# A change to a kernel

A Trainium2 kernel in raw Bass. Each change is traced through the code before it is run; then its result is given, and at the end why.

## The inputs

From the reference program:

~~~python
kernel_name = 'mk_vit_tower_d1_tok_img256_r4_719273'
~~~

The reference program's inputs, by name, type and shape:

~~~text
x: float32 [64, 1, 84, 84]
L0_tok_W: float32 [7, 64]
L0_tok_b: float32 [64]
L0_attn_Q: float32 [8, 32, 64]
L0_attn_K: float32 [8, 32, 64]
L0_attn_VO: float32 [8, 64, 64]
L0_ffn_gamma: float32 [64]
L0_ffn_beta: float32 [64]
L0_ffn_Wr: float32 [64, 8]
L0_ffn_br: float32 [8]
L0_ffn_W1: float32 [8, 64, 128]
L0_ffn_b1: float32 [8, 128]
L0_ffn_W2: float32 [8, 128, 64]
L0_ffn_b2: float32 [8, 64]
~~~

## The kernel

This version passes the check below. Parts that the changes do not touch are left out, as marked.

~~~python
import concourse.bass as bass
from concourse import mybir
from contextlib import ExitStack
F32 = mybir.dt.float32
F32R = mybir.dt.float32r
BF16 = mybir.dt.bfloat16
ALU = mybir.AluOpType
ACT = mybir.ActivationFunctionType
AX = mybir.AxisListType
IMGS, PX, T, D = 64, 84, 64, 64
GRID = 8
HEADS, R = 8, 32
EXPERTS, HID = 8, 128
HALVES, PAIRS = 2, 16
NPAIR = HALVES * PAIRS
GP = 4
GCOL = GP * 2 * T
NG = NPAIR // GP
TOK = IMGS * T
MAPS = 7
FROWS = 64
QCOL = 512
NQ = TOK // (2 * QCOL)
EPS = 1e-5
BIG = -3.0e38
MAGIC = 0x5F3759DF
I32 = mybir.dt.int32
BUSY = (0, 0, 0)
X_BANKS = (0, 1, 2, 3, 5, 6, 7, 5)
def vit_block(nc, x, tok_w, tok_b, wq, wk, wvo, gamma, beta, wr, br, w1, b1, w2, b2,
              ops_c, square_c, pick_c, out):
    ctx = ExitStack()
    with ctx:
        def sb(name, shape, dt=F32):
            return ctx.enter_context(nc.sbuf_tensor(name, shape, dt))
        def sem(name):
            return ctx.enter_context(nc.semaphore(name))
        early = sb("early", [128, IMGS * 2 * PX])
        img = early[0:PX // 2, :].rearrange("r (b s w) -> r b s w", b=IMGS, s=2)
        hid = early[:, 0:4 * QCOL].rearrange("p (b c) -> p b c", b=4)
# ... lines 41 to 77 left out
        gam = sb("gam", [128, 1])
        bet = sb("bet", [128, 1])
        q_s = sb("q_s", [R, HEADS, D])
        k_s = sb("k_s", [R, HEADS, 2, D])
        qk1 = sb("qk1", [128, HEADS * D], F32R)
        qk2 = sb("qk2", [128, HEADS * D], F32R)
        vo = sb("vo", [128, 4, D])
        sc = sb("sc", [128, 2, 512])
        ex = sb("ex", [128, 2, 512])
        pT = sb("pT", [128, 2, 512])
        vv = sb("vv", [128, 2, 2, 4, D])
        mx = sb("mx", [128, 2, HEADS])
        sm = sb("sm", [128, 2, HEADS])
        rs = sb("rs", [128, 2, HEADS])
        oT = sb("oT", [128, NPAIR * T])
        w1_s = sb("w1_s", [128, EXPERTS * HID])
        w1a = sb("w1a", [128, EXPERTS * HID], F32R)
        w1b = sb("w1b", [128, EXPERTS * HID], F32R)
        b1_s = sb("b1_s", [HID, EXPERTS])
        b1f = sb("b1f", [HID, EXPERTS])
        w2_s = sb("w2_s", [HID, EXPERTS, D])
        b2_s = sb("b2_s", [24, D])
        b2r = sb("b2r", [24, D])
        b2p = sb("b2p", [24, 3, D], BF16)
        wr_s = sb("wr_s", [128, EXPERTS])
        wrab = sb("wrab", [128, 2 * EXPERTS], F32R)
        br_s = sb("br_s", [128, EXPERTS])
# ... lines 105 to 119 left out
        banks = ctx.enter_context(nc.psum_tensor("banks", [128, 8, 512], F32))
        ps = [banks[:, b, :] for b in range(8)]
        VPB, TB, OB, SIDE = ps[4], ps[5], ps[6], ps[7]
        YB = ps[6]
        ld_x = [sem(f"ld_x{c}") for c in range(4)]
        ld_row, ld_con, ld_tok, ld_att, ld_ffn, ld_ffp = (sem(n) for n in ("ld_row", "ld_con", "ld_tok", "ld_att", "ld_ffn", "ld_ffp"))
        busy_sb = sem("busy_sb")
        zeroed, consts, wtok_sb, wprep, bias_mm, bias_sb = (sem(n) for n in ("zeroed", "consts", "wtok_sb", "wprep", "bias_mm", "bias_sb"))
        t0_mm, t0_act, t0_dve, t1_mm, t1_act, t1_dve = (sem(n) for n in ("t0_mm", "t0_act", "t0_dve", "t1_mm", "t1_act", "t1_dve"))
        ft_mm, ft_sb, mean_mm, h_mm, h_sb = (sem(n) for n in ("ft_mm", "ft_sb", "mean_mm", "h_mm", "h_sb"))
        qk_mm, qk_half, qk_sb = sem("qk_mm"), sem("qk_half"), sem("qk_sb")
        dve_step = sem("dve_step")
        centred, squared, normed, part1, part2 = (sem(n) for n in ("centred", "squared", "normed", "part1", "part2"))
# ... lines 133 to 137 left out
        side_mm, side_free = sem("side_mm"), sem("side_free")
        join_mm, join_sb, mean_sb, lg_sb, pool_step = (sem(n) for n in ("join_mm", "join_sb", "mean_sb", "lg_sb", "pool_step"))
        rstd_sb, gates_mm, gates_sb = sem("rstd_sb"), sem("gates_mm"), sem("gates_sb")
        lead_v, lead_t, gate_sp = sem("lead_v"), sem("lead_t"), sem("gate_sp")
# ... lines 142 to 144 left out
        def halfs(t, f):
            return t[:, 2 * f:2 * f + 2].rearrange("p k a j e -> p (k a j) e")
        def centre(engine, f):
            c = slice(16 * f, 16 * f + 16)
            return engine.tensor_tensor(halfs(xc, f), halfs(h, f), mean[:, c].unsqueeze(2).to_broadcast([128, 16, D]), ALU.subtract)
        def apply(engine, f):
            c = slice(16 * f, 16 * f + 16)
            return engine.tensor_tensor(halfs(sq, f), halfs(xc, f), rstd[:, c].unsqueeze(2).to_broadcast([128, 16, D]), ALU.mult)
        def second_part(engine, f):
            c = slice(16 * f, 16 * f + 16)
            return engine.tensor_tensor(x12[:, c, 1, :], halfs(sq, f), x12[:, c, 0, :], ALU.subtract)
        def gates(engine, link, f):
            up = lambda ap: ap.unsqueeze(2).to_broadcast([128, 16, EXPERTS])
            engine.wait_ge(lead_t, f + 1)
            engine.tensor_scalar(g1[:, :], lead[:, 1, :], 0.5, 0.5, ALU.mult, ALU.add)
            link(engine.tensor_scalar(g2[:, :], lead[:, 1, :], -0.5, 0.5, ALU.mult, ALU.add))
            engine.tensor_tensor(oh1[:, :, :], oh1[:, :, :], up(g1[:, :]), ALU.mult)
            link(engine.tensor_tensor(oh2[:, :, :], oh2[:, :, :], up(g2[:, :]), ALU.mult))
            link(engine.tensor_tensor(oh1[:, :, :], oh1[:, :, :], oh2[:, :, :], ALU.add))
            link(engine.tensor_copy(gp[:, :, 0, :], oh1[:, :, :]))
            link(engine.tensor_tensor(oh2[:, :, :], oh1[:, :, :], gp[:, :, 0, :], ALU.subtract))
            link(engine.tensor_copy(gp[:, :, 1, :], oh2[:, :, :]))
            engine.tensor_tensor(gp[:, :, 2, :], oh2[:, :, :], gp[:, :, 1, :], ALU.subtract).then_inc(gate_sp, 1)
        def attention(slot, side):
            with slot.engine.Fori(0, NG // 4) as i:
                for q in range(2):
                    for p in range(GP):
                        slot(i * 2 + q, q, p, i * (2 * GP) + (q * GP + p), 2)
            for g in range(NG // 2, NG):
                for p in range(GP):
                    slot(g, g % 2, p, g * GP + p, min(2, NG - 1 - g))
                    side(0, (g - NG // 2) * GP + p)
        def feed_forward(step, side, before_loop=lambda: None):
            for k in range(NQ // 2):
                step(k, lambda n: side(1, 8 * k + n))
            before_loop()
            with step.engine.Fori(NQ // 2, NQ) as k:
                step(k, lambda n: None)
        def on(engine):
            def mark(f):
                f.engine = engine
                return f
            return mark
        @block.sync
        def _(sp):
            xv = x.rearrange("b c (r s) w -> r (b c) (s w)", s=2)
            for c in range(4):
                for f in range(HALVES):
                    b = 32 * f + 8 * c
                    sp.dma_start(img[:, b:b + 8, :, :].rearrange("r b s w -> r b (s w)"), xv[:, b:b + 8, :]).then_inc(ld_x[c], 16)
            sp.dma_start(w1_s[0:D, :].rearrange("d (n k) -> d n k", k=HID), w1.rearrange("n d k -> d n k")).then_inc(ld_ffn, 16)
            sp.dma_start(w1_s[D:128, :].rearrange("d (n k) -> d n k", k=HID), w1.rearrange("n d k -> d n k")).then_inc(ld_ffn, 16)
            sp.dma_start(w2_s[:, :, :], w2.rearrange("n k d -> k n d")).then_inc(ld_ffn, 16)
            sp.dma_start(pick_f[:, :, :], pick_c).then_inc(ld_ffn, 16)
            ov = out.rearrange("(f m a) (i q j) e -> f q a m i (j e)", f=HALVES, a=2, i=GRID, q=2)
            for k in range(NQ):
# ... lines 201 to 205 left out
        def _(pool):
            pool.memset(wrep[:, :], 0.0).then_inc(zeroed, 1)
            pool.wait_ge(zeroed, 1)
            for f in range(HALVES):
                pool.dma_start(wrep[64 * f:64 * f + MAPS * GRID, :], tok_w.unsqueeze(1).to_broadcast([MAPS, GRID, D])).then_inc(ld_tok, 16)
                pool.dma_start(wrep[64 * f + MAPS * GRID:64 * f + MAPS * GRID + 1, :], tok_b.rearrange("(a e) -> a e", a=1)).then_inc(ld_tok, 16)
            for f in range(2):
                c = slice(64 * f, 64 * f + 64)
                pool.dma_start(gam[c, :], gamma.rearrange("(e a) -> e a", a=1)).then_inc(ld_ffp, 16)
                pool.dma_start(bet[c, :], beta.rearrange("(e a) -> e a", a=1)).then_inc(ld_ffp, 16)
                pool.dma_start(wr_s[c, :], wr).then_inc(ld_ffp, 16)
            pool.dma_start(br_s[:, :], br.rearrange("(a e) -> a e", a=1).to_broadcast([128, EXPERTS])).then_inc(ld_ffp, 16)
            for c in range(3):
                pool.dma_start(b2_s[8 * c:8 * c + 8, :], b2).then_inc(ld_ffp, 16)
            with nc.allow_non_contiguous_dma(reason="4 KB of biases, hidden unit on partitions"):
                pool.dma_start(b1_s[:, :], b1.rearrange("n k -> k n")).then_inc(ld_ffp, 16)
            steps = [0]
            def link(ins):
                steps[0] += 1
                ins.then_inc(pool_step, 1)
                pool.wait_ge(pool_step, steps[0])
            pool.wait_ge(ld_ffn, 16 * 4)
            pool.tensor_copy(pick[:, :, :], pick_f[:, :, :]).then_inc(wprep, 1)
            pool.wait_ge(ld_ffp, 16 * 11)
            link(pool.tensor_copy(b2p[:, 0, :], b2_s[:, :]))
            link(pool.tensor_tensor(b2r[:, :], b2_s[:, :], b2p[:, 0, :], ALU.subtract))
            link(pool.tensor_copy(b2p[:, 1, :], b2r[:, :]))
            pool.tensor_tensor(b2p[:, 2, :], b2r[:, :], b2p[:, 1, :], ALU.subtract).then_inc(wprep, 1)
            pool.wait_ge(mean_sb, 1)
            pool.wait_ge(h_sb, 2)
            centre(pool, 1).then_inc(centred, 1)
            def norm(n, b):
                pool.wait_ge(r_done, n + 1)
                pool.tensor_tensor(
                    pn[:, b, :].rearrange("p (q o u) -> p o q u", o=2, u=T),
                    ex[:, b, :].rearrange("p (o q u) -> p o q u", o=2, u=T),
                    rs[:, b, :].rearrange("p (o q) -> p o q", o=2).unsqueeze(3).to_broadcast([128, 2, 4, T]),
                    ALU.mult).then_inc(p_norm, 1)
            norm(0, 0)
            @on(pool)
            def slot(g, gb, p, n, left):
                if p < GP - 1 or left >= 1:
                    norm(n + 1, (p + 1) % 2)
            attention(slot, lambda f, step: None)
            pool.wait_ge(mean_sb, 3)
            centre(pool, 1).then_inc(centred, 1)
            pool.wait_ge(rstd_sb, 1)
# ... lines 253 to 257 left out
        def _(act):
            act.dma_start(ops[:, :], ops_c).then_inc(ld_row, 16)
            act.dma_start(square[:, :], square_c).then_inc(ld_con, 16)
            act.dma_start(q_s[:, :, :], wq.rearrange("h r d -> r h d")).then_inc(ld_att, 16)
            for c in range(2):
                act.dma_start(k_s[:, :, c, :], wk.rearrange("h r d -> r h d")).then_inc(ld_att, 16)
            for o in range(2):
                act.dma_start(vo[64 * o:64 * o + 64, :, :], wvo.rearrange("(q o) d e -> o d q e", o=2)[o]).then_inc(ld_att, 16)
            for c in (1, 3):
                act.wait_ge(t0_mm, c + 1)
                act.activation(t0[:, 4 * c:4 * c + 4, :].rearrange("p m w -> p (m w)"), ps[c][:, 0:4 * PX], ACT.Copy).then_inc(t0_act, 1)
            for c in (1, 3):
                act.wait_ge(t1_mm, c + 1)
                act.activation(t1[:, :, 4 * c:4 * c + 4, :].rearrange("w r m i -> w m r i"),
                               ps[4 + c][0:PX, :].rearrange("w (m r i) -> w m r i", m=4, i=GRID), ACT.Copy).then_inc(t1_act, 1)
            act.wait_ge(qk_mm, 1)
            act.activation(qk1[:, :], ps[1][:, :], ACT.Copy, scale=1.0 / 8.0).then_inc(qk_half, 1)
            def residual(f):
                for a in range(2):
                    act.wait_ge(h_mm, 2 * f + a + 1)
                    if f == 0:
                        act.wait_ge(centred, a + 1)
                    act.activation(h[:, 2 * f:2 * f + 2, a, :, :], ps[2 + 2 * f + a][:, :].rearrange("p (q j e) -> p q j e", q=2, e=D),
                                   ACT.Copy).then_inc(h_sb, 1)
            def squares(f, count):
                act.wait_ge(centred, count)
                act.activation(halfs(sq, f), halfs(xc, f), ACT.Square).then_inc(squared, 1)
            def first_part(f, count):
                act.wait_ge(normed, count)
                act.activation(x12[:, 16 * f:16 * f + 16, 0, :].bitcast(F32R), halfs(sq, f), ACT.Copy).then_inc(part1, 1)
            def xt_out(c):
                act.wait_ge(xt_mm, c + 1)
                f, q, a = c // 4, (c // 2) % 2, c % 2
                act.activation(
                    xT[:, :].rearrange("p (f m a j i) -> p f a j m i", f=2, m=PAIRS, a=2, i=GRID)[:, f, a, 4 * q:4 * q + 4],
                    ps[X_BANKS[c]][:, :].rearrange("p (j m i) -> p j m i", j=4, i=GRID), ACT.Copy).then_inc(xt_act, 1)
            squares(0, 2)
            residual(1)
            residual(0)
            squares(1, 3)
            first_part(0, 1)
            xt_out(1)
            xt_out(3)
            def x_twice(g, gb):
                act.wait_ge(x_mm, g + 1)
                act.activation(xd[:, gb, :], SIDE[:, :], ACT.Copy).then_inc(x_sb, 1)
            def prep(k, gb, q, bank=VPB):
                act.wait_ge(prep_mm, k + 1)
                act.activation(gq[:, gb, q, :], bank[:, :], ACT.Copy).then_inc(prep_sb, 1)
            def exps(n, b):
                act.wait_ge(s_sub, n + 1)
                act.activation(ex[:, b, :], sc[:, b, :], ACT.Exp).then_inc(e_done, 1)
            def values(n, b):
                act.wait_ge(v_mm, n + 1)
                act.activation(vv[:, b].rearrange("p a q e -> p (a q e)"), VPB[:, :], ACT.Copy).then_inc(v_sb, 1)
            x_twice(0, 0)
            for k in range(6):
                if k == 3:
                    first_part(1, 2)
                prep(k, k // 4, k % 4, (VPB, ps[2])[k % 2])
            exps(0, 0)
            xt_out(5)
            xt_out(7)
            values(0, 0)
            exps(1, 1)
            @on(act)
            def slot(g, gb, p, n, left):
                act.wait_ge(t_mm, n + 1)
                act.activation(pT[:, p % 2, :], TB[:, :], ACT.Copy).then_inc(t_sb, 1)
                if p == 0 and left >= 1:
                    x_twice(g + 1, 1 - gb)
                if p < GP - 1 or left >= 1:
                    values(n + 1, (p + 1) % 2)
                if p < 2 and left >= 1:
                    prep(n + 6, 1 - gb, p + 2)
                if p >= 2 and left >= 2:
                    prep(n + 6, gb, p - 2)
                if p < 2 or left >= 1:
                    exps(n + 2, p % 2)
                if p == GP - 1:
                    act.wait_ge(o_mm, g + 1)
                    act.activation(
                        oT[:, :].rearrange("p (j c) -> p j c", j=GRID)[:, :, bass.ds(g * (GP * GRID), GP * GRID)].rearrange("p j (m i) -> p j m i", i=GRID),
                        OB[:, 0:GP * T].rearrange("p (m j i) -> p j m i", m=GP, j=GRID), ACT.Copy).then_inc(o_sb, 1)
            def input_out(f, c):
                act.wait_ge(side_mm, 6 * f + 1 + c)
                act.activation(xfT[:, f * 2048 + c * 512:f * 2048 + c * 512 + 512], SIDE[:, :], ACT.Copy).then_inc(side_free, 1)
            def lead_out(f):
                act.wait_ge(lead_v, f + 1)
                act.activation(lead[:, 1, :], lead[:, 0, :], ACT.Tanh, scale=0.5).then_inc(lead_t, 1)
            def gates_out(f):
                act.wait_ge(side_mm, 6 * f + 6)
                act.activation(gT[:, f * 2048:f * 2048 + 1024], SIDE[0:24, :].bitcast(BF16), ACT.Copy).then_inc(side_free, 1)
            def side(f, step):
                if step == (3, 1)[f]:
                    squares(f, 4 + f)
                if step == (6, 5)[f]:
                    first_part(f, 3 + f)
                first = (8, 7)[f]
                if first <= step < first + 4:
                    input_out(f, step - first)
                if step == 13:
                    lead_out(f)
            attention(slot, side)
            @on(act)
            def step(k, side):
                for n in range(EXPERTS):
                    for a in range(2):
                        b = 2 * (n % 2) + a
                        act.wait_ge(u_mm, k * 16 + (2 * n + a + 1))
                        act.activation(hid[:, b, :], ps[b][:, :], ACT.Gelu, bias=b1f[:, n:n + 1]).then_inc(hid_sb, 1)
                    side(n)
                act.wait_ge(y_mm, k * 8 + 8)
                act.activation(yT[:, :], YB[:, :], ACT.Copy).then_inc(y_sb, 1)
            gates_out(0)
            feed_forward(step, side, lambda: gates_out(1))
        @block.vector
        def _(dve):
            steps = [0]
            def link(ins):
                steps[0] += 1
                ins.then_inc(dve_step, 1)
                dve.wait_ge(dve_step, steps[0])
            def rsqrt(y, v, half_v, t, first, last):
                if first == 0:
                    dve.tensor_scalar(half_v, v, -0.5, None, ALU.mult)
                    link(dve.tensor_scalar(y.bitcast(I32), v.bitcast(I32), 1, None, ALU.logical_shift_right))
                    link(dve.tensor_scalar(y.bitcast(I32), y.bitcast(I32), -1.0, float(MAGIC), ALU.mult, ALU.add))
                for _ in range(first, last):
                    link(dve.tensor_tensor(t, y, y, ALU.mult))
                    link(dve.tensor_tensor(t, t, half_v, ALU.mult))
                    link(dve.scalar_tensor_tensor(y, t, 1.5, y, op0=ALU.add, op1=ALU.mult))
            def weights(part):
                if part == 0:
                    dve.wait_ge(ld_ffn, 16 * 4)
                    dve.wait_ge(ld_ffp, 16 * 11)
                    link(dve.tensor_scalar(w1a[:, :], w1_s[:, :], gam[:, :], None, ALU.mult))
                    dve.scalar_tensor_tensor(w1b[:, :], w1_s[:, :], gam[:, :], w1a[:, :].bitcast(F32),
                                             op0=ALU.mult, op1=ALU.subtract).then_inc(wprep, 1)
                    link(dve.tensor_scalar(wrab[:, 0:EXPERTS], wr_s[:, :], gam[:, :], None, ALU.mult))
                    dve.scalar_tensor_tensor(wrab[:, EXPERTS:2 * EXPERTS], wr_s[:, :], gam[:, :], wrab[:, 0:EXPERTS].bitcast(F32),
                                             op0=ALU.mult, op1=ALU.subtract).then_inc(wprep, 1)
                if part == 1:
                    dve.wait_ge(bias_mm, 1)
                    dve.tensor_tensor(b1f[:, :], b1_s[:, :], ps[7][:, 128:136], ALU.add).then_inc(bias_sb, 1)
                    dve.tensor_tensor(brf[:, :], br_s[:, :], ps[7][:, 136:144], ALU.add).then_inc(bias_sb, 1)
            dve.memset(busy[:, :], 1.0).then_inc(busy_sb, 1)
            dve.wait_ge(ld_con, 16)
            dve.tensor_copy(identb[:, :], ident[:, :]).then_inc(consts, 1)
            dve.tensor_copy(fold[:, :], fold_f[:, :]).then_inc(consts, 1)
            dve.wait_ge(ld_tok, 64)
            link(dve.reduce_sum(wavg[:, :], wrep[:, :], axis=AX.X))
            link(dve.tensor_scalar(wavg[:, :], wavg[:, :], 1.0 / D, None, ALU.mult))
            dve.tensor_scalar(wmean[:, :], mask[:, :], wavg[:, :], None, ALU.mult).then_inc(wtok_sb, 1)
            dve.tensor_tensor(wtok[:, :, :], wrep[:, :].unsqueeze(1).to_broadcast([128, GRID, D]),
                              mask[:, :].unsqueeze(2).to_broadcast([128, GRID, D]), ALU.mult).then_inc(wtok_sb, 1)
            for c in (0, 2):
                dve.wait_ge(t0_mm, c + 1)
                dve.tensor_copy(t0[:, 4 * c:4 * c + 4, :].rearrange("p m w -> p (m w)"), ps[c][:, 0:4 * PX]).then_inc(t0_dve, 1)
            for c in (0, 2):
                dve.wait_ge(t1_mm, c + 1)
                dve.tensor_copy(t1[:, :, 4 * c:4 * c + 4, :].rearrange("w r m i -> w m r i"),
                                ps[4 + c][0:PX, :].rearrange("w (m r i) -> w m r i", m=4, i=GRID)).then_inc(t1_dve, 1)
            dve.wait_ge(ft_mm, 1)
            dve.tensor_scalar(feat[:, :], ps[0][:, 0:256], one[:, :], None, ALU.add).then_inc(ft_sb, 1)
            dve.wait_ge(qk_half, 1)
            dve.scalar_tensor_tensor(qk2[:, :], ps[1][:, :], 1.0 / 8.0, qk1[:, :].bitcast(F32),
                                     op0=ALU.mult, op1=ALU.subtract).then_inc(qk_sb, 1)
            dve.wait_ge(mean_mm, 1)
            link(dve.tensor_copy(mean[:, :].rearrange("p (f q a j) -> p f q a j", f=2, q=2, a=2)[:, 0],
                                 ps[0][:, 0:16].rearrange("p (a q j) -> p q a j", a=2, q=2)))
            link(dve.tensor_copy(mean[:, :].rearrange("p (f q a j) -> p f q a j", f=2, q=2, a=2)[:, 1],
                                 ps[6][:, 0:16].rearrange("p (a q j) -> p q a j", a=2, q=2)))
            dve.sem_inc(mean_sb, 1)
            for a in range(2):
                    dve.wait_ge(h_mm, a + 1)
                    for q in range(2):
                        k = q
                        ins = dve.tensor_tensor(
                            xc[:, k, a, :, :], ps[2 + a][:, 256 * q:256 * q + 256].rearrange("p (j e) -> p j e", j=4),
                            mean[:, 8 * k + 4 * a:8 * k + 4 * a + 4].unsqueeze(2).to_broadcast([128, 4, D]), ALU.subtract)
                    ins.then_inc(centred, 1)
            def scale(f, count, one_eps, eps):
                c = slice(16 * f, 16 * f + 16)
                dve.wait_ge(squared, count)
                link(dve.reduce_sum(var[:, c], halfs(sq, f), axis=AX.X))
                link(dve.tensor_scalar(var[:, c], var[:, c], one_eps / D, eps, ALU.mult, ALU.add))
            def newton(f, first=0, last=3):
                c = slice(16 * f, 16 * f + 16)
                rsqrt(rstd[:, c], var[:, c], hvar[:, c], tmp[:, c], first, last)
            def xt_out(c):
                dve.wait_ge(xt_mm, c + 1)
                f, q, a = c // 4, (c // 2) % 2, c % 2
                dve.tensor_copy(
                    xT[:, :].rearrange("p (f m a j i) -> p f a j m i", f=2, m=PAIRS, a=2, i=GRID)[:, f, a, 4 * q:4 * q + 4],
                    ps[X_BANKS[c]][:, :].rearrange("p (j m i) -> p j m i", j=4, i=GRID)).then_inc(xt_dve, 1)
            scale(0, 1, 1.0, EPS)
            newton(0)
            apply(dve, 0).then_inc(normed, 1)
            scale(1, 2, 1.0, EPS)
            dve.wait_ge(part1, 1)
            second_part(dve, 0).then_inc(part2, 1)
            weights(1)
            xt_out(0)
            xt_out(2)
            newton(1)
            apply(dve, 1).then_inc(normed, 1)
            def less_max(n, b):
                dve.wait_ge(s_mm, n + 1)
                raw = banks[:, 2 * b:2 * b + 2, 0:256].rearrange("p o (q u) -> p o q u", u=T)
                peak = mx[:, b, :].rearrange("p (o q) -> p o q", o=2)
                dve.reduce_max(peak, raw, axis=AX.X).then_inc(mx_done, 1)
                dve.wait_ge(mx_done, n + 1)
                dve.tensor_tensor(sc[:, b, :].rearrange("p (o q u) -> p o q u", o=2, u=T), raw,
                                  peak.unsqueeze(3).to_broadcast([128, 2, 4, T]), ALU.subtract).then_inc(s_sub, 1)
            def sums(n, b):
                dve.wait_ge(e_done, n + 1)
                dve.reduce_sum(sm[:, b, :], ex[:, b, :].rearrange("p (h u) -> p h u", u=T), axis=AX.X).then_inc(sm_done, 1)
                dve.wait_ge(sm_done, n + 1)
                dve.reciprocal(rs[:, b, :], sm[:, b, :]).then_inc(r_done, 1)
            dve.wait_ge(part1, 2)
            second_part(dve, 1).then_inc(part2, 1)
            less_max(0, 0)
            sums(0, 0)
            less_max(1, 1)
            xt_out(4)
            xt_out(6)
            weights(0)
            @on(dve)
            def slot(g, gb, p, n, left):
                if p < GP - 1 or left >= 1:
                    sums(n + 1, (p + 1) % 2)
                if p < 2 or left >= 1:
                    less_max(n + 2, p % 2)
            def first_largest(src, onehot, top):
                up = lambda ap: ap.unsqueeze(2).to_broadcast([128, 16, EXPERTS])
                link(dve.reduce_max(top[:, :], src[:, :, :], axis=AX.X))
                link(dve.tensor_tensor(onehot[:, :, :], src[:, :, :], up(top[:, :]), ALU.is_equal))
                link(dve.tensor_tensor(ca[:, :, :], onehot[:, :, :], rev[:, :].unsqueeze(1).to_broadcast([128, 16, EXPERTS]), ALU.mult))
                link(dve.reduce_max(at[:, :], ca[:, :, :], axis=AX.X))
                link(dve.tensor_tensor(onehot[:, :, :], ca[:, :, :], up(at[:, :]), ALU.is_equal))
            def join(f, q):
                k = 2 * f + q
                bank = SIDE if f == 0 else ps[4 + q]
                dve.wait_ge(join_mm, k + 1)
                hk = h[:, k].rearrange("p a j e -> p j a e")
                dve.tensor_tensor(hk, hk, bank[:, :].rearrange("p (j a e) -> p j a e", j=4, e=D), ALU.add).then_inc(join_sb, 1)
            def means(f):
                c = slice(16 * f, 16 * f + 16)
                dve.wait_ge(join_sb, 2 * f + 2)
                link(dve.reduce_sum(mean[:, c], halfs(h, f), axis=AX.X))
                dve.tensor_scalar(mean[:, c], mean[:, c], 1.0 / D, None, ALU.mult).then_inc(mean_sb, 1)
            def gates_out(f):
                dve.wait_ge(gates_mm, f + 1)
                dve.tensor_copy(gT[:, f * 2048 + 1024:f * 2048 + 2048], YB[0:24, :].bitcast(BF16)).then_inc(gates_sb, 1)
            def side(f, step):
                if f == 0 and step < 2:
                    join(0, step)
                if f == 0 and step == 1:
                    means(0)
                if f == 0 and step == 2:
                    dve.wait_ge(mean_sb, 2)
                    centre(dve, f).then_inc(centred, 1)
                if step == (3, 1)[f]:
                    scale(f, 3 + f, 1.0 + EPS, EPS * EPS)
                if f == 0 and step == 4:
                    newton(0)
                if f == 1 and step == 2:
                    newton(1, 0, 1)
                if f == 1 and step == 3:
                    newton(1, 1, 3)
                    dve.sem_inc(rstd_sb, 1)
                if f == 0 and step == 5:
                    apply(dve, f).then_inc(normed, 1)
                if f == 0 and step == 7:
                    dve.wait_ge(part1, 3)
                    second_part(dve, f).then_inc(part2, 1)
                if step == (12, 11)[f]:
                    dve.wait_ge(side_mm, 6 * f + 5)
                    E3 = [128, 16, EXPERTS]
                    two = SIDE[:, 0:256].rearrange("p (s c n) -> p s c n", c=2, n=EXPERTS)
                    link(dve.tensor_tensor(lg[:, :, :], two[:, :, 0, :], brf[:, :].unsqueeze(1).to_broadcast(E3), ALU.add))
                    dve.tensor_tensor(lg[:, :, :], lg[:, :, :], two[:, :, 1, :], ALU.add).then_inc(lg_sb, 1)
                    dve.wait_ge(lg_sb, f + 1)
                    first_largest(lg, oh1, top1)
                if step == (13, 12)[f]:
                    link(dve.scalar_tensor_tensor(lg2[:, :, :], oh1[:, :, :], BIG, lg[:, :, :], op0=ALU.mult, op1=ALU.add))
                    first_largest(lg2, oh2, top2)
                    dve.tensor_tensor(lead[:, 0, :], top1[:, :], top2[:, :], ALU.subtract).then_inc(lead_v, 1)
                if f == 0 and step == 14:
                    gates(dve, link, 0)
            attention(slot, side)
            def result(k, done):
                dve.wait_ge(yt_mm, done)
                hk = h[:, :, :, :, :].rearrange("p k a j e -> p (k a j e)")[:, bass.ds(k * 512, 512)].rearrange(
                    "p (a j e) -> p j a e", a=2, e=D)
                dve.tensor_tensor(hk, hk, ps[7][:, :].rearrange("p (j a e) -> p j a e", j=4, e=D), ALU.add).then_inc(h_out, 1)
# ... lines 555 to 558 left out
            def step(k, side):
                if isinstance(k, int) and k == 0:
                    dve.wait_ge(side_free, 5)
                else:
# ... lines 563 to 565 left out
                dve.tensor_copy(gTs[:, :], gT[:, bass.ds(k * (2 * QCOL), 2 * QCOL)]).then_inc(gts_sb, 1)
                if isinstance(k, int) and k == 0:
                    means(1)
                for n in range(EXPERTS):
                    for a in range(2):
# ... lines 571 to 573 left out
                        if n >= 2:
                            dve.wait_ge(y_mm, k * 8 + (n - 1))
                        dve.tensor_tensor(hw[:, b, :], hid[:, b, :], ps[4 + a][:, :], ALU.mult).then_inc(hw_sb, 1)
                    if n == 0 and not (isinstance(k, int) and k == 0):
                        result(k - 1, k)
                    side(n)
            def second_gates():
                gates_out(1)
                dve.wait_ge(side_free, 10)
                dve.wait_ge(gates_sb, 2)
            feed_forward(step, side, second_gates)
            result(NQ - 1, NQ)
        @block.tensor
        def _(pe):
            def keep_busy(count):
                for _ in range(count):
                    pe.matmul(ps[7][:, :], busy[:, :], busy[:, :].unsqueeze(1).to_broadcast([128, 4, 128]), start=True, stop=True)
            pe.wait_ge(busy_sb, 1)
            keep_busy(BUSY[0])
            pe.wait_ge(ld_row, 16)
            for c in range(4):
                pe.wait_ge(ld_x[c], 32)
                for r in range(2):
                    for q in range(4):
                        b = 32 * (q // 2) + 8 * c + q % 2
                        last = pe.matmul(banks[32 * q:32 * q + 32, c, 0:4 * PX], rowop[:, r, :], img[:, b:b + 7:2, r, :],
                                         start=r == 0, stop=r == 1)
                last.then_inc(t0_mm, 1)
            pe.wait_ge(ld_con, 16)
            for c in range(4):
                pe.wait_ge((t0_dve, t0_act)[c % 2], c // 2 + 1)
                for m in range(4):
                    last = pe.transpose(ps[4 + c][0:PX, 128 * m:128 * m + 128], t0[:, 4 * c + m, :], ident[:, :])
                last.then_inc(t1_mm, 1)
            keep_busy(BUSY[1])
            pe.wait_ge(t1_act, 2)
            pe.wait_ge(t1_dve, 2)
            tv = t1[:, :, :, :].rearrange("w (f a r) m i -> w f a r (m i)", f=2, a=2)
            for r in range(4):
                for f in range(HALVES):
                    last = pe.matmul(ps[0][64 * f:64 * f + 64, 0:256], colop[:, r, :], tv[:, f, :, r, :], start=r == 0, stop=r == 3)
            last.then_inc(ft_mm, 1)
            pe.wait_ge(ld_att, 80)
            for hd in range(HEADS):
                last = pe.matmul(ps[1][:, hd * D:(hd + 1) * D], k_s[:, hd, :, :], q_s[:, hd, :], start=True, stop=True)
            last.then_inc(qk_mm, 1)
            pe.wait_ge(ft_sb, 1)
            pe.wait_ge(wtok_sb, 2)
            for m in range(4):
                f, a = m // 2, m % 2
                last = pe.matmul(ps[6 * f][:, 8 * a:8 * a + 8], feat[64 * f:64 * f + 64, 128 * a:128 * a + 128],
                                 wmean[64 * f:64 * f + 64, :], start=True, stop=True)
            last.then_inc(mean_mm, 1)
            for m in range(4):
                f, a = m // 2, m % 2
                pe.matmul(ps[2 + m][:, :], feat[64 * f:64 * f + 64, 128 * a:128 * a + 128],
                          wtok[64 * f:64 * f + 64, :, :].rearrange("k j e -> k (j e)"), start=True, stop=True).then_inc(h_mm, 1)
            pe.wait_ge(ld_ffn, 16 * 4)
            pe.wait_ge(ld_ffp, 16 * 11)
            for n in range(EXPERTS):
                pe.matmul(ps[7][:, 128 + n:129 + n], w1_s[0:D, n * HID:(n + 1) * HID], bet[0:D, :], start=True, stop=True)
            pe.matmul(ps[7][:, 136:144], bet[0:D, :].to_broadcast([D, 128]), wr_s[0:D, :], start=True, stop=True).then_inc(bias_mm, 1)
            keep_busy(BUSY[2])
            def x_turned(c):
                bank = ps[X_BANKS[c]]
                for j in range(4):
                    last = pe.transpose(bank[:, 128 * j:128 * j + 128], x12[:, 4 * c + j, :, :].rearrange("p a e -> p (a e)"), ident[:, :])
                last.then_inc(xt_mm, 1)
            pe.wait_ge(h_sb, 4)
            pe.wait_ge(part2, 1)
            for c in range(4):
                x_turned(c)
            pe.wait_ge(consts, 2)
            pe.wait_ge(qk_sb, 1)
            pe.wait_ge(xt_act, 2)
            pe.wait_ge(xt_dve, 2)
            def x_twice(g):
                pe.matmul(SIDE[:, :], fold[:, :], xT[:, bass.ds(g * GCOL, GCOL)], start=True, stop=True).then_inc(x_mm, 1)
            def prep(g, q, bank=VPB):
                cols = xT[:, bass.ds(g * GCOL, GCOL)]
                w = slice(128 * q, 128 * q + 128)
                pe.matmul(bank[:, :], qk1[:, w], cols, start=True, stop=False)
                pe.matmul(bank[:, :], qk2[:, w], cols, start=False, stop=True).then_inc(prep_mm, 1)
            def scores(n, gb, p, b):
                for o, a in ((0, 0), (1, 1), (1, 0), (0, 1)):
                    t0 = 128 * p + 64 * a
                    last = pe.matmul(banks[64 * a:64 * a + 64, 2 * b + o, 0:256], xd[64 * o:64 * o + 64, gb, t0:t0 + 64],
                                     gq[64 * o:64 * o + 64, gb, :, t0:t0 + 64], start=True, stop=True)
                last.then_inc(s_mm, 1)
            def values(n, gb, p):
                for a in range(2):
                    for o in range(2):
                        t0 = 128 * p + 64 * a
                        last = pe.matmul(VPB[64 * o:64 * o + 64, 256 * a:256 * a + 256], xd[64 * o:64 * o + 64, gb, t0:t0 + 64],
                                         vo[64 * o:64 * o + 64, :, :].rearrange("p q e -> p (q e)"), start=True, stop=True)
                last.then_inc(v_mm, 1)
            pe.wait_ge(bias_sb, 2)
            x_twice(0)
            for k in range(6):
                if k >= 2:
                    pe.wait_ge(prep_sb, k - 1)
                prep(k // 4, k % 4, (VPB, ps[2])[k % 2])
            pe.wait_ge(x_sb, 1)
            scores(0, 0, 0, 0)
            pe.wait_ge(prep_sb, 6)
            scores(1, 0, 1, 1)
            pe.wait_ge(part2, 2)
            for c in range(4, 8):
                if c == 7:
                    pe.wait_ge(xt_dve, 3)
                x_turned(c)
            values(0, 0, 0)
            pe.wait_ge(xt_dve, 4)
            pe.wait_ge(xt_act, 4)
            @on(pe)
            def slot(g, gb, p, n, left):
                total = NPAIR
                if isinstance(n, int):
                    pe.wait_ge(prep_sb, min(n + 6, total))
                else:
                    pe.wait_ge(prep_sb, n + 6)
                if p == 2 and left >= 1:
                    pe.wait_ge(x_sb, g + 2)
                pe.wait_ge(v_sb, n + 1)
                pe.wait_ge(p_norm, n + 1)
                for q in range(4):
                    last = pe.transpose(TB[:, 128 * q:128 * q + 128], pn[:, p % 2, 128 * q:128 * q + 128], ident[:, :])
                last.then_inc(t_mm, 1)
                if p == 0 and left >= 1:
                    if isinstance(n, int) and n > NPAIR // 2:
                        pe.wait_ge(join_sb, 2)
                    x_twice(g + 1)
                if p < GP - 1:
                    values(n + 1, gb, p + 1)
                elif left >= 1:
                    values(n + 1, 1 - gb, 0)
                if p < 2:
                    scores(n + 2, gb, p + 2, p % 2)
                elif left >= 1:
                    scores(n + 2, 1 - gb, p - 2, p % 2)
                if (p < 2 and left >= 1) or left >= 2:
                    pe.wait_ge(v_sb, n + 2)
                    prep(g + 1 if p < 2 else g + 2, (p + 2) % 4)
                pe.wait_ge(t_sb, n + 1)
                for q in range(4):
                    for a in range(2):
                        last = pe.matmul(OB[64 * a:64 * a + 64, T * p:T * p + T], vv[:, p % 2, a, q, :],
                                         pT[:, p % 2, 128 * q + 64 * a:128 * q + 64 * a + 64], start=q == 0, stop=q == 3)
                if p == GP - 1:
                    last.then_inc(o_mm, 1)
            def outputs(f, q):
                if f == 0 and q == 0:
                    pe.wait_ge(x_sb, NG // 2 + 2)
                if q == 0:
                    pe.wait_ge(o_sb, 4 * f + 4)
                if f == 0 and q == 1:
                    pe.wait_ge(join_sb, 1)
                bank = SIDE if f == 0 else ps[4 + q]
                for j in range(4):
                    c = 256 * (4 * q + j) + 128 * f
                    last = pe.transpose(bank[:, 128 * j:128 * j + 128], oT[:, c:c + 128], ident[:, :])
                last.then_inc(join_mm, 1)
            def gates_turned(f, c):
                bank = (SIDE, YB)[c]
                if c == 0:
                    pe.wait_ge(gate_sp, f + 1)
                    pe.wait_ge(lg_sb, f + 1)
                elif f == 1:
                    pe.wait_ge(y_sb, 2)
                for s in range(8):
                    last = pe.transpose(bank[0:24, :].bitcast(BF16)[:, 128 * s:128 * s + 128],
                                        gp[:, 8 * c + s, :, :].rearrange("p c n -> p (c n)"), identb[:, :])
                last.then_inc((side_mm, gates_mm)[c], 1)
            def input_turned(f, c):
                if c == 0:
                    pe.wait_ge(part2, 3 + f)
                    if f == 0:
                        pe.wait_ge(x_sb, NG)
                if f == 1 and c == 2:
                    pe.wait_ge(h_out, 1)
                if 5 * f + c:
# ... lines 755 to 759 left out
            def logits(f):
                if f == 0:
                    pe.wait_ge(wprep, 4)
                pe.wait_ge(side_free, 5 * f + 4)
                for s in range(16):
                    t = f * 2048 + 128 * s
                    last = pe.matmul(SIDE[:, 16 * s:16 * s + 16], xfT[:, t:t + 128], wrab[:, :], start=True, stop=True)
                last.then_inc(side_mm, 1)
            def hidden(k, n):
                for a in range(2):
                    b = 2 * (n % 2) + a
                    if n >= 2:
                        pe.wait_ge(hid_sb, k * 16 + (2 * (n - 2) + a + 1))
                    cols = xfT[:, bass.ds(k * (2 * QCOL) + a * QCOL, QCOL)]
                    pe.matmul(ps[b][:, :], w1a[:, n * HID:(n + 1) * HID], cols, start=True, stop=False)
                    pe.matmul(ps[b][:, :], w1b[:, n * HID:(n + 1) * HID], cols, start=False, stop=True).then_inc(u_mm, 1)
            def side(f, step):
                if f == 0 and step < 2:
                    outputs(0, step)
                first = (8, 6)[f]
                if first <= step < first + 4:
                    input_turned(f, step - first)
                if step == (12, 10)[f]:
                    logits(f)
                if f == 0 and step >= 14:
                    hidden(0, step - 14)
            attention(slot, side)
            @on(pe)
            def step(k, side):
                def spread(n):
                    for a in range(2):
                        if n >= 1:
                            pe.wait_ge(hw_sb, k * 16 + (2 * (n - 1) + a + 1))
                        pe.matmul(ps[4 + a][:, :], pick[:, n, :], gTs[:, a * QCOL:(a + 1) * QCOL], start=True, stop=True).then_inc(g_mm, 1)
                first = isinstance(k, int) and k == 0
                if not first:
                    hidden(k, 0)
# ... lines 797 to 820 left out
            def turned(done):
                pe.wait_ge(y_sb, done)
                if isinstance(done, int) and done == 1:
                    pe.wait_ge(side_free, 7)
                for j in range(4):
                    last = pe.transpose(ps[7][:, 128 * j:128 * j + 128], yT[:, 128 * j:128 * j + 128], ident[:, :])
                last.then_inc(yt_mm, 1)
# ... lines 828 to 831 left out
            def second_gates():
                gates_turned(1, 0)
                gates_turned(1, 1)
                pe.wait_ge(side_free, 10)
                pe.wait_ge(gates_sb, 2)
            feed_forward(step, side, second_gates)
            turned(NQ)
def _half_size(n):
    import numpy as np
    lo, hi = np.zeros((n // 2, n)), np.zeros((n // 2, n))
    for i in range(n // 2):
        lo[i, 2 * i] = lo[i, 2 * i + 1] = hi[i, 2 * i] = 0.7071067811865476
        hi[i, 2 * i + 1] = -0.7071067811865476
    return lo, hi
def _resize(n, m):
    import numpy as np
    at = (np.arange(m) + 0.5) * n / m - 0.5
    w = np.maximum(0.0, 1.0 - np.abs(at[:, None] - np.arange(n)[None]) * m / n)
    return w / w.sum(1, keepdims=True)
def _constants():
# ... lines 852 to 865 left out
    rev = np.tile(EXPERTS - np.arange(EXPERTS), (128, 1))
    fold = np.tile(np.eye(D), (2, 2))
    mask, one = np.zeros((2, FROWS, GRID)), np.zeros((2, FROWS, 1))
    mask[:, :MAPS * GRID] = np.tile(np.eye(GRID), (MAPS, 1))
# ... lines 870 to 876 left out
_INS = ['x', 'L0_tok_W', 'L0_tok_b', 'L0_attn_Q', 'L0_attn_K', 'L0_attn_VO', 'L0_ffn_gamma', 'L0_ffn_beta', 'L0_ffn_Wr',
        'L0_ffn_br', 'L0_ffn_W1', 'L0_ffn_b1', 'L0_ffn_W2', 'L0_ffn_b2']
_CONST = ['ops', 'square', 'pick']
def kernel(**inputs):
# ... lines 881 to 887 left out
    for name, a in given:
        arrays[f"in_{name}_dram"] = a
        args.append(nc.dram_tensor(f"in_{name}_dram", a.shape, _mybir.dt.from_np(a.dtype), kind="ExternalInput").ap())
    args.append(nc.dram_tensor("out_dram", (IMGS, T, D), _mybir.dt.float32, kind="ExternalOutput").ap())
# ... lines 892 to 895 left out
~~~

## The check

Each version is built for the chip and then run in the instruction-level simulator with its race detector on. The run must end, and the outputs must be finite and agree with the reference within bounds. A version can fail by a data race, a semaphore race, a deadlock, NaN or inf, wrong values, a read of memory that it has not written, or a refusal by the build. The simulator fills memory that was never written with NaN and refuses most reads of bytes that still belong to an earlier tile. The race detector takes semaphore waits and drains, with what follows from them, as order. Queue order serves between TensorE's matmuls and transposes, except in the row-tile case below; on another engine it does not order a compute instruction's write after an earlier compute instruction's read, whatever the distance. It also counts as data races, when nothing orders them, two engines on one PSUM bank and 32-partition quadrant, reads included; two matmuls from different row tiles of one tiling mode into one bank and quadrant; and two Pool instructions in which different Q7 cores both read or both write the same 16 partitions, the cores being counted from each operand's start partition. A wait on an engine's compute instruction covers its earlier compute instructions. Most reads of SBUF or PSUM bytes last written under another tensor's name are refused, padding included.

## Change 1, to the kernel above

~~~diff
--- before.py
+++ after.py
@@ -25,7 +25,7 @@
 BIG = -3.0e38
 MAGIC = 0x5F3759DF
 I32 = mybir.dt.int32
-BUSY = (0, 0, 0)
+BUSY = (3, 14, 8)
 X_BANKS = (0, 1, 2, 3, 5, 6, 7, 5)
 def vit_block(nc, x, tok_w, tok_b, wq, wk, wvo, gamma, beta, wr, br, w1, b1, w2, b2,
               ops_c, square_c, pick_c, out):
@@ -270,8 +270,6 @@
                 act.wait_ge(t1_mm, c + 1)
                 act.activation(t1[:, :, 4 * c:4 * c + 4, :].rearrange("w r m i -> w m r i"),
                                ps[4 + c][0:PX, :].rearrange("w (m r i) -> w m r i", m=4, i=GRID), ACT.Copy).then_inc(t1_act, 1)
-            act.wait_ge(qk_mm, 1)
-            act.activation(qk1[:, :], ps[1][:, :], ACT.Copy, scale=1.0 / 8.0).then_inc(qk_half, 1)
             def residual(f):
                 for a in range(2):
                     act.wait_ge(h_mm, 2 * f + a + 1)
@@ -294,6 +292,8 @@
             squares(0, 2)
             residual(1)
             residual(0)
+            act.wait_ge(qk_mm, 1)
+            act.activation(qk1[:, :], ps[1][:, :], ACT.Copy, scale=1.0 / 8.0).then_inc(qk_half, 1)
             squares(1, 3)
             first_part(0, 1)
             xt_out(1)
@@ -420,9 +420,6 @@
                                 ps[4 + c][0:PX, :].rearrange("w (m r i) -> w m r i", m=4, i=GRID)).then_inc(t1_dve, 1)
             dve.wait_ge(ft_mm, 1)
             dve.tensor_scalar(feat[:, :], ps[0][:, 0:256], one[:, :], None, ALU.add).then_inc(ft_sb, 1)
-            dve.wait_ge(qk_half, 1)
-            dve.scalar_tensor_tensor(qk2[:, :], ps[1][:, :], 1.0 / 8.0, qk1[:, :].bitcast(F32),
-                                     op0=ALU.mult, op1=ALU.subtract).then_inc(qk_sb, 1)
             dve.wait_ge(mean_mm, 1)
             link(dve.tensor_copy(mean[:, :].rearrange("p (f q a j) -> p f q a j", f=2, q=2, a=2)[:, 0],
                                  ps[0][:, 0:16].rearrange("p (a q j) -> p q a j", a=2, q=2)))
@@ -457,7 +454,9 @@
             scale(1, 2, 1.0, EPS)
             dve.wait_ge(part1, 1)
             second_part(dve, 0).then_inc(part2, 1)
-            weights(1)
+            dve.wait_ge(qk_half, 1)
+            dve.scalar_tensor_tensor(qk2[:, :], ps[1][:, :], 1.0 / 8.0, qk1[:, :].bitcast(F32),
+                                     op0=ALU.mult, op1=ALU.subtract).then_inc(qk_sb, 1)
             xt_out(0)
             xt_out(2)
             newton(1)
@@ -478,6 +477,7 @@
             dve.wait_ge(part1, 2)
             second_part(dve, 1).then_inc(part2, 1)
             less_max(0, 0)
+            weights(1)
             sums(0, 0)
             less_max(1, 1)
             xt_out(4)
@@ -589,7 +589,6 @@
                 for _ in range(count):
                     pe.matmul(ps[7][:, :], busy[:, :], busy[:, :].unsqueeze(1).to_broadcast([128, 4, 128]), start=True, stop=True)
             pe.wait_ge(busy_sb, 1)
-            keep_busy(BUSY[0])
             pe.wait_ge(ld_row, 16)
             for c in range(4):
                 pe.wait_ge(ld_x[c], 32)
@@ -605,7 +604,6 @@
                 for m in range(4):
                     last = pe.transpose(ps[4 + c][0:PX, 128 * m:128 * m + 128], t0[:, 4 * c + m, :], ident[:, :])
                 last.then_inc(t1_mm, 1)
-            keep_busy(BUSY[1])
             pe.wait_ge(t1_act, 2)
             pe.wait_ge(t1_dve, 2)
             tv = t1[:, :, :, :].rearrange("w (f a r) m i -> w f a r (m i)", f=2, a=2)
@@ -613,10 +611,7 @@
                 for f in range(HALVES):
                     last = pe.matmul(ps[0][64 * f:64 * f + 64, 0:256], colop[:, r, :], tv[:, f, :, r, :], start=r == 0, stop=r == 3)
             last.then_inc(ft_mm, 1)
-            pe.wait_ge(ld_att, 80)
-            for hd in range(HEADS):
-                last = pe.matmul(ps[1][:, hd * D:(hd + 1) * D], k_s[:, hd, :, :], q_s[:, hd, :], start=True, stop=True)
-            last.then_inc(qk_mm, 1)
+            keep_busy(BUSY[0])
             pe.wait_ge(ft_sb, 1)
             pe.wait_ge(wtok_sb, 2)
             for m in range(4):
@@ -628,12 +623,11 @@
                 f, a = m // 2, m % 2
                 pe.matmul(ps[2 + m][:, :], feat[64 * f:64 * f + 64, 128 * a:128 * a + 128],
                           wtok[64 * f:64 * f + 64, :, :].rearrange("k j e -> k (j e)"), start=True, stop=True).then_inc(h_mm, 1)
-            pe.wait_ge(ld_ffn, 16 * 4)
-            pe.wait_ge(ld_ffp, 16 * 11)
-            for n in range(EXPERTS):
-                pe.matmul(ps[7][:, 128 + n:129 + n], w1_s[0:D, n * HID:(n + 1) * HID], bet[0:D, :], start=True, stop=True)
-            pe.matmul(ps[7][:, 136:144], bet[0:D, :].to_broadcast([D, 128]), wr_s[0:D, :], start=True, stop=True).then_inc(bias_mm, 1)
-            keep_busy(BUSY[2])
+            pe.wait_ge(ld_att, 80)
+            for hd in range(HEADS):
+                last = pe.matmul(ps[1][:, hd * D:(hd + 1) * D], k_s[:, hd, :, :], q_s[:, hd, :], start=True, stop=True)
+            last.then_inc(qk_mm, 1)
+            keep_busy(BUSY[1])
             def x_turned(c):
                 bank = ps[X_BANKS[c]]
                 for j in range(4):
@@ -667,7 +661,6 @@
                         last = pe.matmul(VPB[64 * o:64 * o + 64, 256 * a:256 * a + 256], xd[64 * o:64 * o + 64, gb, t0:t0 + 64],
                                          vo[64 * o:64 * o + 64, :, :].rearrange("p q e -> p (q e)"), start=True, stop=True)
                 last.then_inc(v_mm, 1)
-            pe.wait_ge(bias_sb, 2)
             x_twice(0)
             for k in range(6):
                 if k >= 2:
@@ -677,12 +670,19 @@
             scores(0, 0, 0, 0)
             pe.wait_ge(prep_sb, 6)
             scores(1, 0, 1, 1)
+            values(0, 0, 0)
+            pe.wait_ge(ld_ffn, 16 * 4)
+            pe.wait_ge(ld_ffp, 16 * 11)
+            for n in range(EXPERTS):
+                pe.matmul(ps[7][:, 128 + n:129 + n], w1_s[0:D, n * HID:(n + 1) * HID], bet[0:D, :], start=True, stop=True)
+            pe.matmul(ps[7][:, 136:144], bet[0:D, :].to_broadcast([D, 128]), wr_s[0:D, :], start=True, stop=True).then_inc(bias_mm, 1)
             pe.wait_ge(part2, 2)
+            pe.wait_ge(bias_sb, 2)
             for c in range(4, 8):
                 if c == 7:
                     pe.wait_ge(xt_dve, 3)
                 x_turned(c)
-            values(0, 0, 0)
+            keep_busy(BUSY[2])
             pe.wait_ge(xt_dve, 4)
             pe.wait_ge(xt_act, 4)
             @on(pe)
~~~

### Trace

1. Hunks in order.
- `BUSY` becomes (3, 14, 8), so `keep_busy` now issues matmuls into `ps[7]` from `busy`.
- ACT: the `qk1` copy (reads `ps[1]`, incs `qk_half`) moves behind `residual(0)`.
- DVE: the `qk2` op (reads `ps[1]`, incs `qk_sb`) moves from before the `mean` copies to after `second_part(dve, 0)`.
- DVE: `weights(1)` (reads `ps[7]` columns 128:144, incs `bias_sb`) moves behind `less_max(0, 0)`.
- PE: two `keep_busy` calls are removed. `keep_busy(3)` goes after `ft_mm`, `keep_busy(14)` after the qk matmuls.
- PE: the qk matmuls into `ps[1]` move behind the `h_mm` matmuls.
- PE: the bias matmuls into `ps[7]`, `values(0, 0, 0)` and `wait_ge(bias_sb, 2)` move around the second `x_turned` loop. `keep_busy(8)` follows that loop.

2. Do the moved qk matmuls overwrite live data in `ps[1]`? Its earlier content is t0 chunk 1, read by ACT with `t0_act`. PE passed `wait_ge((t0_dve, t0_act)[c % 2], c // 2 + 1)` for c=1, so the bank is free. The operands are covered by `ld_att` at 80: one q load, two k loads, two vo loads, 5 × 16.

3. ACT `qk1`: it waits `qk_mm` 1. Can `x_turned(1)`, which writes `ps[X_BANKS[1]] = ps[1]`, catch it? PE first waits `part2` 1. DVE increments that after `part1` 1, which ACT increments in `first_part(0, 1)`, later than `qk1` on ACT. DVE's wait on that later ACT instruction covers `qk1`. ACT's read is ordered.

4. DVE `qk2`: the order on DVE is now `second_part(dve, 0).then_inc(part2, 1)`, then `dve.wait_ge(qk_half, 1)`, then the read of `ps[1][:, :]` with `.then_inc(qk_sb, 1)`. PE runs `pe.wait_ge(h_sb, 4)`, `pe.wait_ge(part2, 1)`, then `x_turned(0)` into bank 0 and `x_turned(1)` into bank 1. `pe.wait_ge(qk_sb, 1)` stands after the whole loop. Does any wait before `x_turned(1)` follow the `qk2` read? `h_sb` comes from ACT's residuals. `part2` reaches 1 when `second_part` ends, before `qk2` on the same engine, and a wait covers only earlier instructions. The `keep_busy(14)` between gives no order. So the four transposes write all 512 columns of bank 1 on all quadrants while DVE may read the same bytes. In the old order `qk2` preceded `part2`, which closed this. The PSUM page of the Trainium skill makes a TensorE write beside a VectorE read in one bank and quadrant a collision whatever the columns. This is an unordered pair on every schedule.

5. Could the kernel stop before that point? ACT `squares(0, 2)` needs `centred` 2 from DVE, which needs `h_mm` 2 and `mean_mm` 1, both issued ahead of qk on PE. `scale(1, 2)` needs `squared` 2. ACT gives it after `qk1`, with `centred` 3 from Pool behind `h_sb` 2. Then `part1` 1 and `part2` 1 arrive. No cycle appears.

6. Later waits: `weights(1)` needs `bias_mm` after `less_max(0, 0)`, which needs `s_mm` 1. PE gives `scores(0)`, `scores(1)`, `values` and then bias without waiting on `bias_sb`. ACT reaches prep 6 before `exps(0, 0)`, its `first_part(1, 2)` needing only `normed` 2. No cycle here either.

7. Bias in `ps[7]`: `x_twice(0)` filled SIDE and ACT reads it. `wait_ge(x_sb, 1)` precedes `scores(0)`, so the bias matmuls are ordered. `x_turned(6)` into bank 7 follows `bias_sb` 2. `values(0, 0, 0)` writes bank 4, last read by prep k=4, covered by `prep_sb` 6. All closed.

8. `keep_busy(3)` and `keep_busy(14)` write `ps[7]` before it has any reader: t1 chunk 3 was released by `t1_act` 2. `keep_busy(8)` is different. `x_turned(6)` puts `xT` data in bank 7, read by DVE `xt_out(6)` as the fourth `xt_dve`. PE waits only `xt_dve` 3 at c=7, then runs `x_turned(7)` into bank 5, then eight matmuls into `ps[7]`, and only afterwards `wait_ge(xt_dve, 4)`. That is a second unordered write over a reader, likely also giving wrong `xT`.

9. The declaration of `busy` is left out, so its dtype and shape stay open. The output of `keep_busy` is one 512-column bank.

10. Weighing: two PSUM races, both certain by the ordering. The first met is bank 1, `x_turned(1)` against the `qk2` read, and bank 7 follows. Wrong values would only be a consequence. The forecast is a data race report.

Verdict before the run: it fails with a data race (chance of passing: 2 in 100).

### Result

The version failed with a data race.

~~~text
PsumBankConflict: PSUM bank conflict (core 0): PE WRITE(banks) and the earlier DVE READ(banks) both use PSUM bank 1, partitions 0-31, and nothing orders them: the earlier instruction is DVE instruction #37 and engine PE is only synchronized with DVE instructions through #36.
Prior Instruction I-773 : DVE TensorScalarPtr wait:S[qk_half]>=1 out=[dt.float32r@qk2_set:[[512, 128], [1, 512]]] in=[dt.float32@banks_set+512:[[4096, 128], [1, 512]], 0.125, dt.float32@qk1_set:[[512, 128], [1, 512]]] op0=AluOpType.mult reverse0=False op1=AluOpType.subtract reverse1=False apply_transpose=False is_tensor_scalar_addr=False is_scalar_tensor_tensor=True is_tensor_tensor_scan=False negate_second_output=False  update:S[qk_sb]++1
Current Instruction I-1569 :  PE Matmult out=[dt.float32@banks_set+512:[[4096, 128], [1, 128]]] in=[dt.float32@square_set:[[273, 128], [1, 128]], dt.float32@x12_set+512:[[4096, 128], [1, 128]]] start_tensor_calc=True stop_tensor_calc=True is_transpose=True tile_size=(128, 128) tile_position=(0, 0) 
~~~

## Trying a fix

Step 4 found it: I-773, DVE instruction #37, is the `qk2` read, and I-1569 is `x_turned(1)` on bank 1; `part2` covers DVE only through #36. `qk_sb` must precede the transposes. Step 8's race in bank 7 needs `xt_dve` 4 before `keep_busy(BUSY[2])`.

~~~diff
--- before.py
+++ after.py
@@ -636,8 +636,8 @@
             pe.wait_ge(h_sb, 4)
             pe.wait_ge(part2, 1)
+            pe.wait_ge(qk_sb, 1)
             for c in range(4):
                 x_turned(c)
             pe.wait_ge(consts, 2)
-            pe.wait_ge(qk_sb, 1)
             pe.wait_ge(xt_act, 2)
             pe.wait_ge(xt_dve, 2)
@@ -683,6 +683,6 @@
                     pe.wait_ge(xt_dve, 3)
                 x_turned(c)
+            pe.wait_ge(xt_dve, 4)
             keep_busy(BUSY[2])
-            pe.wait_ge(xt_dve, 4)
             pe.wait_ge(xt_act, 4)
             @on(pe)
~~~

`qk_sb` 1 orders both reads of bank 1, since `qk2` itself waits for `qk_half`. No cycle arises: `qk_mm` is issued earlier on PE, and nothing ahead of `qk2` needs `x_turned`. The fourth `xt_dve` is `xt_out(6)`, so bank 7 has no reader when the last `keep_busy` writes it. No count changes. The left-out declaration of `busy`, whose matmuls now run, is the main remaining risk. Chance of passing: 90 in 100.

The patched version passed the check.

It was not run on a chip. The patch cures the fault by ordering the reads before the writes. Bank 1 alone needs `qk_sb`, so `x_turned(0)` gives up its overlap with `qk2`; a wait at `c == 1` would keep it. The last `keep_busy` no longer fills the wait for `xt_dve` 4. No run tested the bank 7 hunk alone.

## Why change 1 failed

The deciding rule is from the PSUM page of the Trainium skill and the stated check: two engines on one bank and quadrant need an order. In the starting kernel `qk2` preceded the `mean` copies and so `part2`, which covered it. A chip is exposed too: that page measured `PSUM_COLLISION` with status 1004, and mostly wrong data for colliding readers. The same bytes are also overwritten, so `qk2` could take transposed data.

The trace in hindsight. The forecast was right, by the real cause; step 4 decided it. Step 1 is false in "two `keep_busy` calls are removed": the diff removes three and adds three, at new places. No later step rests on that count. Step 8's second race is sound on the printed code, but no message shows it: the failing run reported bank 1, and the patched version mends both places at once. The pass of the patched version, in which two waits are only moved earlier, which breaks no cycle, bears out steps 5 and 6 on the absence of a deadlock.

To carry over. When a PSUM read is moved later on its engine, check that the next access by another engine to the same bank and quadrant still waits for that read or for something ordered after it, directly or through other engines; a wait placed after that access, as change 1 left the one on `qk_sb`, does not protect the read.
